# A change to a kernel

A Trainium2 kernel in raw Bass. Each change is traced through the code before it is run; then its result is given, and at the end why.

## The inputs

From the reference program:

~~~python
kernel_name = 'mk_adaln_ffn_d1_seqx_r4_36aad2'
~~~

The reference program's inputs, by name, type and shape:

~~~text
x: float32 [32, 64, 512]
itok_B_1_198: int32 [32]
L0_cond_weights: float32 [200, 64, 64]
L0_ffn_gate_W_packed: int32 [4096, 256]
L0_ffn_gate_scales: float32 [4096, 16]
L0_ffn_up_W_packed: int32 [4096, 256]
L0_ffn_up_scales: float32 [4096, 16]
L0_ffn_down_W_packed: int32 [512, 2048]
L0_ffn_down_scales: float32 [512, 128]
~~~

## The kernel

This version passes the check below.

~~~python
from contextlib import ExitStack
import concourse.bass as bass
from concourse import mybir
F32 = mybir.dt.float32
F16 = mybir.dt.float16
I32 = mybir.dt.int32
U16 = mybir.dt.uint16
U32 = mybir.dt.uint32
ALU = mybir.AluOpType
ACT = mybir.ActivationFunctionType
AX = mybir.AxisListType
P = 128
G = 4
R = 32
N = 512
LO_UP = 2.0 ** 11
H_EXP = 14
W_EXP = 12
INTER_EXP = -13
LEAST = 2.0 ** -100
EXP_BITS = 0x7F800000
GELU_C = 0.7978845608028654
GELU_A = 0.044715
CODE_MASK = 0x8E00
CODE_EXP = 14
def build(nc, x, itok, cond_w, gate_q, gate_s, up_q, up_s, down_q, down_s, out):
    B, C, H = x.shape
    SAMPLES, _, D = cond_w.shape
    MLP = gate_q.shape[0]
    TOK = B * D
    TG = TOK // N
    TT = TOK // P
    TPG = N // P
    KC = H // P
    SC = MLP // (2 * P)
    BG = 2 * G * KC
    BLK = 3 * BG
    PIECES = 6
    PB = BLK // PIECES
    PW = PB * R
    RING = TT // TPG
    SCALES = MLP * H // R // P
    HP = R // 2
    assert C == 64 and D == 64 and BG == 2 * H // R and TG == 4 and SC % 2 == 0
    ctx = ExitStack()
    with ctx:
        def sb(name, shape, dt):
            return ctx.enter_context(nc.sbuf_tensor(name, shape, dt))
        def sem(name):
            return ctx.enter_context(nc.semaphore(name))
        acc = sb("acc", [P, TT, H], F32)
        h_hi = sb("h_hi", [P, KC, TOK], F16)
        h_lo = sb("h_lo", [P, KC, TOK], F16)
        w_hi = sb("w_hi", [P, 2 * BLK, R], F16)
        w_lo = sb("w_lo", [P, 2 * BLK, R], F16)
        w_down_small = sb("w_down_small", [P, 2 * BG, R], F16)
        inter_hi = sb("inter_hi", [P, 2, 2, N], F16)
        inter_lo = sb("inter_lo", [P, 2, 2, N], F16)
        packed = sb("packed", [P, 2 * BLK, HP], I32)
        scales = sb("scales", [P, 2 * BLK], F32)
        shifted = sb("shifted", [P, 2, PB * HP], I32)
        codes = sb("codes", [P, 2, PB * HP], U16)
        w_row = sb("w_row", [P, PW], F32)
        w_col = sb("w_col", [P, 3, PW], F32)
        scale_now = sb("scale_now", [P, PB], F32)
        poly = sb("poly", [P, 2, N], F32)
        tanh = sb("tanh", [P, 2, N], F32)
        inter = sb("inter", [P, 2, N], F32)
        x_col = sb("x_col", [P, RING, 2, H], F32)
        h_full = sb("h_full", [P, KC, TOK], F32)
        all_scales = sb("all_scales", [P, 3, SCALES + 1], F32)
        w_max = sb("w_max", [P, 3], F32)
        w_top = sb("w_top", [P, 3], F32)
        w_factor = sb("w_factor", [P, 3], F32)
        h_max = sb("h_max", [P, TT // 2 + 1], F32)
        h_most = sb("h_most", [P, 1], F32)
        behind = sb("behind", [P, P], I32)
        identity = sb("identity", [P, P], F32)
        ones = sb("ones", [3, P], F32)
        w_largest = sb("w_largest", [3, 1], F32)
        w_diagonal = sb("w_diagonal", [3, 3], F32)
        h_largest = sb("h_largest", [1, 1], F32)
        h_top = sb("h_top", [P, 1], F32)
        h_factor = sb("h_factor", [P, 1], F32)
        gate_unit = sb("gate_unit", [P, 1], F32)
        down_unit = sb("down_unit", [P, 1], F32)
        h_square = sb("h_square", [P, 1], F32)
        w_product = sb("w_product", [P, 1], F32)
        mix = sb("mix", [P, TT, D], F32)
        mix_pair = sb("mix_pair", [P, TT, P // C, D], F32)
        who = sb("who", [P, B], I32)
        held = sb("held", [P, B], I32)
        chan = sb("chan", [P, TT], I32)
        row = sb("row", [P, TT], U32)
        bank = ctx.enter_context(nc.psum_tensor("bank", [P, 8, N], F32))
        rows_ps, all_ps = bank[:, 7, 0:P], bank[:, 7, P:P + 3]
        gate_ps = [bank[:, 0, :], bank[:, 2, :]]
        up_ps = [bank[:, 1, :], bank[:, 3, :]]
        x_loaded = [sem(f"x_loaded{t}") for t in range(TT // 2)]
        who_loaded = sem("who_loaded")
        chan_made = sem("chan_made")
        who_held = sem("who_held")
        row_made = sem("row_made")
        scales_loaded = sem("scales_loaded")
        least_set = sem("least_set")
        w_max_done = sem("w_max_done")
        behind_made = sem("behind_made")
        identity_made = sem("identity_made")
        w_max_turned = sem("w_max_turned")
        w_largest_done = sem("w_largest_done")
        w_diagonal_done = sem("w_diagonal_done")
        w_top_done = sem("w_top_done")
        w_power_done = sem("w_power_done")
        w_factor_done = sem("w_factor_done")
        h_full_done = sem("h_full_done")
        h_max_done = sem("h_max_done")
        h_most_done = sem("h_most_done")
        h_most_turned = sem("h_most_turned")
        h_largest_done = sem("h_largest_done")
        h_top_done = sem("h_top_done")
        h_power_done = sem("h_power_done")
        h_factor_done = sem("h_factor_done")
        unit_done = sem("unit_done")
        units_ready = sem("units_ready")
        w_small_done = sem("w_small_done")
        mix_cleared = sem("mix_cleared")
        mix_placed = sem("mix_placed")
        mix_loaded = [sem(f"mix_loaded{t}") for t in range(TT // 2)]
        packed_loaded = [[sem(f"packed_loaded{p}{k}") for k in range(3)] for p in range(2)]
        x_turned = sem("x_turned")
        h_ready = sem("h_ready")
        h_hi_done = sem("h_hi_done")
        h_scaled_done = sem("h_scaled_done")
        h_lo_done = sem("h_lo_done")
        shift_done = sem("shift_done")
        codes_done = sem("codes_done")
        scale_done = sem("scale_done")
        w_row_done = sem("w_row_done")
        w_col_done = sem("w_col_done")
        w_hi_done = sem("w_hi_done")
        w_lo_done = sem("w_lo_done")
        gate_ready = sem("gate_ready")
        up_ready = sem("up_ready")
        square_done = sem("square_done")
        poly_done = sem("poly_done")
        arg_done = sem("arg_done")
        tanh_done = sem("tanh_done")
        gelu_done = sem("gelu_done")
        inter_done = sem("inter_done")
        inter_hi_done = sem("inter_hi_done")
        inter_lo_done = sem("inter_lo_done")
        down_ready = sem("down_ready")
        acc_done = sem("acc_done")
        stored = sem("stored")
        x_tok = x.rearrange("(t b) c h -> t (b c) h", b=P // C)
        out_tok = out.rearrange("(t b) c h -> t (b c) h", b=P // C)
        LOADS = 2 * G
        def steps(eng, step):
            step(0, 0, 0, first=True)
            step(0, 0, 1, second=True)
            with eng.Fori(0, 2) as j:
                step(0, 1, j)
            with eng.Fori(1, SC // 2 - 1) as s:
                with eng.Fori(0, 2) as j:
                    step(s, 0, j)
                with eng.Fori(0, 2) as j:
                    step(s, 1, j)
            with eng.Fori(0, 2) as j:
                step(SC // 2 - 1, 0, j)
            with eng.Fori(0, 2) as j:
                step(SC // 2 - 1, 1, j, last=True)
        def number(s, par, j, q):
            return s * (2 * TG) + j * 2 + (par * TG + q)
        GATE, UP, DOWN = range(3)
        def stored_piece(t, slot, kind, half):
            if kind == DOWN:
                return t.rearrange("p (s n h o m) w -> p s n h o (m w)", s=2, n=3, h=2, o=1)[:, slot, kind, half]
            return t.rearrange("p (s n g c k) w -> p s n c g (k w)", s=2, n=3, c=2, k=KC)[:, slot, kind, half]
        def weight_piece(t, slot, kind, half):
            if kind == DOWN:
                return t.rearrange("p (s n h a k) r -> p s n h a k r", s=2, n=3, h=2, k=KC)[:, slot, kind, half]
            return t.rearrange("p (s n c k g) r -> p s n c g k r", s=2, n=3, c=2, k=KC)[:, slot, kind, half]
        def in_blocks(t):
            return t.rearrange("p (a k r) -> p a k r", k=KC, r=R)
        def piece(s, par, j, kind):
            return s * (2 * PIECES) + j * 3 + (par * PIECES + kind), par % 2, kind, j
        FIRST = [(0, 0, GATE, 0), (1, 0, UP, 0), (2, 0, GATE, 1), (3, 0, UP, 1),
                 (4, 0, DOWN, 0), (5, 0, DOWN, 1)]
        block = ctx.enter_context(nc.Block())
        @block.sync
        def _(sp):
            sp.dma_start(who[:, :], itok.rearrange("(o b) -> o b", o=1).to_broadcast([P, B])
                         ).then_inc(who_loaded, 16)
            def load(sc, par, kind):
                words, scale = ((gate_q, gate_s), (up_q, up_s), (down_q, down_s))[kind]
                rows = bass.ds(sc * (2 * P), 2 * P)
                blocks = slice(par * BLK + kind * BG, par * BLK + (kind + 1) * BG)
                run = 2 if kind == DOWN else KC
                for g in range(G):
                    to = slice(g * R, (g + 1) * R)
                    if kind == DOWN:
                        w_from = words[:, bass.ds(sc * (2 * G * HP) + g * 2 * HP, 2 * HP)]
                        s_from = scale[:, bass.ds(sc * (2 * G) + g * 2, 2)]
                    else:
                        w_from = words[rows, g * KC * HP:(g + 1) * KC * HP]
                        s_from = scale[rows, g * KC:(g + 1) * KC]
                    sp.dma_start(packed[to, blocks, :].rearrange("r (b k) w -> r b (k w)", k=run),
                                 w_from.rearrange("(b r) w -> r b w", r=R)).then_inc(packed_loaded[par][kind], 16)
                    sp.dma_start(scales[to, blocks].rearrange("r (b k) -> r b k", k=run),
                                 s_from.rearrange("(b r) k -> r b k", r=R)).then_inc(packed_loaded[par][kind], 16)
            def load_x(pair):
                tiles = slice(pair * 2, pair * 2 + 2)
                sp.dma_start(acc[:, tiles, :], x_tok[tiles].rearrange("t p h -> p t h")
                             ).then_inc(x_loaded[pair], 16)
            load_x(0)
            load_x(1)
            load_x(2)
            load(0, 0, GATE)
            load_x(3)
            load(0, 0, UP)
            for pair in range(4, TT // 2):
                sp.wait_ge(x_turned, (pair - 2) * 2)
                load_x(pair)
            load(0, 0, DOWN)
            for kind in (GATE, UP, DOWN):
                load(1, 1, kind)
            with sp.Fori(1, SC // 2) as s:
                for par in range(2):
                    sp.wait_ge(w_row_done, s * (2 * PIECES) - (1 - par) * PIECES)
                    for kind in (GATE, UP, DOWN):
                        load(s * 2 + par, par, kind)
            for t in range(TT):
                sp.wait_ge(acc_done, (SC - 1) * TT + t + 1)
                sp.dma_start(out_tok[t], acc[:, t, :]).then_inc(stored, 16)
            sp.wait_ge(stored, 16 * TT)
        @block.gpsimd
        def _(pool):
            for b in range(P // C):
                nc.gpsimd.iota(chan[b * C:(b + 1) * C, :], [[0, TT]], base=0,
                               channel_multiplier=1).then_inc(chan_made, 1)
            pool.wait_ge(chan_made, P // C)
            nc.gpsimd.iota(behind[:, :], [[1, P]], base=0, channel_multiplier=-1).then_inc(behind_made, 1)
            pool.wait_ge(row_made, 2)
            def gather(t):
                pool.indirect_dma_start(
                    out=mix[:, t, :], out_offset=None,
                    in_=cond_w.rearrange("s c d -> (s c) d"),
                    in_offset=bass.IndirectOffsetOnAxis(ap=row[:, t:t + 1], axis=0)
                ).then_inc(mix_loaded[t // 2], 16)
            def weights_lo(n, slot, kind, half):
                pool.wait_ge(w_hi_done, n + 1)
                nc.gpsimd.tensor_tensor(weight_piece(w_lo, slot, kind, half), in_blocks(w_col[:, kind, :]),
                                        weight_piece(w_hi, slot, kind, half),
                                        ALU.subtract).then_inc(w_lo_done, 1)
            def hidden_lo(t, kc):
                pool.wait_ge(h_scaled_done, (t - 1) * KC + kc + 1)
                part = (slice(None), kc, slice(t * N, (t + 1) * N))
                nc.gpsimd.tensor_tensor(h_lo[part], h_full[part], h_hi[part],
                                        ALU.subtract).then_inc(h_lo_done, 1)
            for t in range(TT):
                gather(t)
            weights_lo(*FIRST[0])
            weights_lo(*FIRST[1])
            pool.wait_ge(h_lo_done, KC)
            hidden_lo(1, 0)
            weights_lo(*FIRST[2])
            hidden_lo(1, 1)
            hidden_lo(1, 2)
            weights_lo(*FIRST[3])
            weights_lo(*FIRST[4])
            hidden_lo(1, 3)
            hidden_lo(2, 0)
            weights_lo(*FIRST[5])
            for kc in (1, 2, 3):
                hidden_lo(2, kc)
            for kc in range(KC):
                hidden_lo(3, kc)
            def step(s, par, j, first=False, second=False, last=False):
                if not last:
                    for kind in (GATE, UP, DOWN):
                        weights_lo(*piece(s, par + 1, j, kind))
            steps(pool, step)
        @block.scalar
        def _(act):
            for kind, scale in enumerate((gate_s, up_s, down_s)):
                act.dma_start(all_scales[:, kind, 0:SCALES],
                              scale.rearrange("(p n) k -> p (n k)", p=P)).then_inc(scales_loaded, 16)
            def turn_x(pair):
                act.wait_ge(x_loaded[pair], 16)
                if pair >= RING:
                    act.wait_ge(h_ready, pair - RING + 1)
                for i in range(2):
                    nc.scalar.activation(
                        x_col[:, pair % RING, i, :].rearrange("p (k g r) -> p g k r", k=KC, r=R),
                        acc[:, pair * 2 + i, :].rearrange("p (g k r) -> p g k r", k=KC, r=R),
                        ACT.Copy).then_inc(x_turned, 1)
            def keep_h(pair):
                act.wait_ge(h_ready, pair + 1)
                nc.scalar.activation(
                    h_full[:, :, pair * 2 * P:(pair + 1) * 2 * P].rearrange("p k (i t) -> p i k t", i=2),
                    bank[:, pair % 4 * 2:pair % 4 * 2 + 2, :].rearrange("p i (k t) -> p i k t", k=KC),
                    ACT.Copy).then_inc(h_full_done, 1)
            def weights_hi(n, slot, kind, half):
                act.wait_ge(w_col_done, n + 1)
                hi = weight_piece(w_hi, slot, kind, half)
                nc.scalar.activation(hi, in_blocks(w_col[:, kind, :]), ACT.Copy).then_inc(w_hi_done, 1)
                if kind == DOWN:
                    act.wait_ge(w_hi_done, n + 1)
                    nc.scalar.activation(
                        w_down_small[:, :, :].rearrange("p (s h a k) r -> p s h a k r", s=2, h=2, k=KC)[:, slot, half],
                        hi, ACT.Copy, scale=1.0 / LO_UP).then_inc(w_small_done, 1)
            def hidden_hi(t, kc):
                part = (slice(None), kc, slice(t * N, (t + 1) * N))
                nc.scalar.activation(h_hi[part], h_full[part], ACT.Copy,
                                     scale=h_factor[:, :]).then_inc(h_hi_done, 1)
                if t:
                    act.wait_ge(h_hi_done, t * KC + kc + 1)
                    nc.scalar.activation(h_full[part], h_full[part], ACT.Copy,
                                         scale=h_factor[:, :]).then_inc(h_scaled_done, 1)
            for pair in range(RING):
                turn_x(pair)
            for pair in range(TT // 2):
                keep_h(pair)
                if pair + RING < TT // 2:
                    turn_x(pair + RING)
                if pair == 2:
                    weights_hi(*FIRST[0])
            weights_hi(*FIRST[1])
            act.wait_ge(h_factor_done, 1)
            act.wait_ge(h_full_done, TT // 2)
            for kc in range(KC):
                hidden_hi(0, kc)
            hidden_hi(1, 0)
            weights_hi(*FIRST[2])
            hidden_hi(1, 1)
            hidden_hi(1, 2)
            weights_hi(*FIRST[3])
            left = {(0, 0): ([(1, 3)], [(2, 0)]), (0, 1): ([(2, 1)], [(2, 2), (2, 3)]),
                    (1, 0): ([(3, 0)], [(3, 1)]), (1, 1): ([(3, 2)], [(3, 3)])}
            act.wait_ge(units_ready, 1)
            def step(s, par, j, first=False, second=False, last=False):
                for q in range(2):
                    u = number(s, par, j, q)
                    for c in range(2):
                        act.wait_ge(gate_ready, u * 2 + (c + 1))
                        nc.scalar.activation(poly[:, c, :], gate_ps[c], ACT.Square,
                                             scale=gate_unit[:, :]).then_inc(square_done, 1)
                        if first and q == 0:
                            weights_hi(*FIRST[4 + c])
                        elif first:
                            weights_hi(*piece(s, par + 1, j, UP if c else GATE))
                        elif c == 1 and not last:
                            weights_hi(*piece(s, par + 1, j, DOWN if q else GATE))
                        act.wait_ge(arg_done, u * 2 + (c + 1))
                        nc.scalar.activation(tanh[:, c, :], tanh[:, c, :], ACT.Tanh).then_inc(tanh_done, 1)
                        if first:
                            for chunk in left[q, c][0]:
                                hidden_hi(*chunk)
                        act.wait_ge(inter_done, u * 2 + (c + 1))
                        if not first:
                            act.wait_ge(down_ready, u * TPG - TPG)
                        nc.scalar.activation(inter_hi[:, q, c, :], inter[:, c, :], ACT.Copy,
                                             scale=1.0 / LO_UP).then_inc(inter_hi_done, 1)
                        if first:
                            for chunk in left[q, c][1]:
                                hidden_hi(*chunk)
                    if first and q:
                        weights_hi(*piece(s, par + 1, j, DOWN))
                    elif not (first or last) and q == 0:
                        weights_hi(*piece(s, par + 1, j, UP))
            steps(act, step)
        @block.vector
        def _(dve):
            nc.vector.memset(mix_pair[:, :, :, :], 0.0).then_inc(mix_cleared, 1)
            dve.wait_ge(who_loaded, 16)
            nc.vector.tensor_scalar(held[:, :], who[:, :], 0.0, float(SAMPLES - 1), ALU.max,
                                    ALU.min).then_inc(who_held, 1)
            dve.wait_ge(who_held, 1)
            dve.wait_ge(chan_made, P // C)
            for b in range(P // C):
                half = slice(b * C, (b + 1) * C)
                nc.vector.scalar_tensor_tensor(row[half, :], held[half, :].rearrange("p (t b) -> p b t", b=P // C)[:, b],
                                               float(C), chan[half, :], ALU.mult, ALU.add).then_inc(row_made, 1)
            nc.vector.memset(all_scales[:, :, SCALES:], LEAST).then_inc(least_set, 1)
            nc.vector.memset(h_max[:, TT // 2:], LEAST).then_inc(least_set, 1)
            nc.vector.memset(ones[:, :], 1.0).then_inc(identity_made, 1)
            dve.wait_ge(behind_made, 1)
            nc.vector.tensor_scalar(identity[:, :], behind[:, :], 0.0, None, ALU.is_equal).then_inc(identity_made, 1)
            def unpack(n, slot, kind, half, loads):
                dve.wait_ge(packed_loaded[slot][kind], loads * (16 * LOADS))
                runs = 1 if kind == DOWN else G
                for t in range(2):
                    nc.vector.tensor_scalar(shifted[:, t, :].rearrange("p (a w) -> p a w", a=runs),
                                            stored_piece(packed, slot, kind, half), 28 - 4 * t, 3,
                                            ALU.logical_shift_left,
                                            ALU.arith_shift_right).then_inc(shift_done, 1)
            def mask(n, slot, kind, half):
                dve.wait_ge(shift_done, n * 2 + 2)
                nc.vector.tensor_scalar(codes[:, :, :],
                                        shifted[:, :, :].bitcast(U16).rearrange("p t (w e) -> p t w e", e=2)[:, :, :, 1],
                                        CODE_MASK, None, ALU.bitwise_and).then_inc(codes_done, 1)
                runs = 1 if kind == DOWN else G
                nc.vector.tensor_scalar(scale_now[:, :].rearrange("p (a k) -> p a k", a=runs),
                                        stored_piece(scales[:, :].unsqueeze(2), slot, kind, half),
                                        w_factor[:, kind:kind + 1], None, ALU.mult).then_inc(scale_done, 1)
            def scale(n, slot, kind, half):
                dve.wait_ge(codes_done, n + 1)
                dve.wait_ge(scale_done, n + 1)
                nc.vector.tensor_tensor(
                    w_row[:, :].rearrange("p (b i t) -> p t b i", t=2, i=HP),
                    codes[:, :, :].bitcast(F16).rearrange("p t (b i) -> p t b i", i=HP),
                    scale_now[:, :].unsqueeze(1).unsqueeze(3).to_broadcast([P, 2, PB, HP]),
                    ALU.mult).then_inc(w_row_done, 1)
            def turn(n, slot, kind, half, before=3):
                dve.wait_ge(w_row_done, n + 1)
                if before:
                    dve.wait_ge(w_lo_done, n - (before - 1))
                nc.vector.transpose(w_col[:, kind, :], w_row[:, :]).then_inc(w_col_done, 1)
            def first_piece(p, before=0):
                unpack(*p, 1)
                mask(*p)
                scale(*p)
                turn(*p, before)
            def largest_h(pair):
                dve.wait_ge(h_full_done, pair + 1)
                nc.vector.tensor_reduce(h_max[:, pair:pair + 1], h_full[:, :, pair * 2 * P:(pair + 1) * 2 * P],
                                        AX.XY, ALU.max, apply_absolute_value=True).then_inc(h_max_done, 1)
            def power(top, n, done):
                nc.vector.tensor_scalar(top[:, :].bitcast(I32), all_ps[:, 0:n].bitcast(I32), EXP_BITS, None,
                                        ALU.bitwise_and).then_inc(done, 1)
                dve.wait_ge(done, 1)
            def inverse(out, top, exp, done):
                nc.vector.tensor_scalar(out[:, :].bitcast(I32), top[:, :].bitcast(I32), -1.0,
                                        float((254 + exp) << 23), ALU.mult, ALU.add).then_inc(done, 1)
            def hidden_lo():
                for kc in range(KC):
                    part = (slice(None), kc, slice(0, N))
                    dve.wait_ge(h_hi_done, kc + 1)
                    nc.vector.scalar_tensor_tensor(h_lo[part], h_full[part], h_factor[:, :], h_hi[part],
                                                   ALU.mult, ALU.subtract).then_inc(h_lo_done, 1)
            def place_mix(pair):
                dve.wait_ge(mix_loaded[pair], 16 * 2)
                for b in range(P // C):
                    part = (slice(b * C, (b + 1) * C), slice(pair * 2, pair * 2 + 2))
                    nc.vector.tensor_copy(mix_pair[part + (b,)], mix[part]).then_inc(mix_placed, 1)
            dve.wait_ge(mix_cleared, 1)
            dve.wait_ge(scales_loaded, 16 * 3)
            dve.wait_ge(least_set, 2)
            nc.vector.tensor_reduce(w_max[:, :], all_scales[:, :, :], AX.X, ALU.max,
                                    apply_absolute_value=True).then_inc(w_max_done, 1)
            dve.wait_ge(w_max_turned, 1)
            nc.vector.tensor_reduce(w_largest[:, :], rows_ps[0:3], AX.X, ALU.max).then_inc(w_largest_done, 1)
            dve.wait_ge(w_largest_done, 1)
            nc.vector.tensor_scalar(w_diagonal[:, :], identity[0:3, 0:3], w_largest[:, :], None,
                                    ALU.mult).then_inc(w_diagonal_done, 1)
            place_mix(0)
            dve.wait_ge(w_top_done, 1)
            power(w_top, 3, w_power_done)
            inverse(w_factor, w_top, W_EXP + CODE_EXP, w_factor_done)
            dve.wait_ge(w_factor_done, 1)
            unpack(*FIRST[0], 1)
            mask(*FIRST[0])
            scale(*FIRST[0])
            place_mix(1)
            turn(*FIRST[0], 0)
            place_mix(2)
            first_piece(FIRST[1])
            for pair in range(3, TT // 2):
                place_mix(pair)
                if pair == 6:
                    unpack(*FIRST[2], 1)
                    mask(*FIRST[2])
                largest_h(pair - 3)
            for pair in range(TT // 2 - 3, TT // 2):
                largest_h(pair)
            dve.wait_ge(h_max_done, TT // 2)
            nc.vector.tensor_reduce(h_most[:, :], h_max[:, :], AX.X, ALU.max).then_inc(h_most_done, 1)
            nc.vector.tensor_scalar(w_product[:, :], w_top[:, 0:1], w_top[:, 1:2], w_top[:, 2:3],
                                    ALU.mult, ALU.mult).then_inc(unit_done, 1)
            scale(*FIRST[2])
            dve.wait_ge(h_most_turned, 1)
            nc.vector.tensor_reduce(h_largest[:, :], rows_ps[0:1], AX.X, ALU.max).then_inc(h_largest_done, 1)
            turn(*FIRST[2], 2)
            dve.wait_ge(h_top_done, 1)
            power(h_top, 1, h_power_done)
            inverse(h_factor, h_top, H_EXP, h_factor_done)
            nc.vector.tensor_scalar(gate_unit[:, :], h_top[:, :], w_top[:, 0:1], 2.0 ** -(H_EXP + W_EXP),
                                    ALU.mult, ALU.mult).then_inc(unit_done, 1)
            nc.vector.tensor_scalar(h_square[:, :], h_top[:, :], h_top[:, :], 2.0 ** -(INTER_EXP + W_EXP),
                                    ALU.mult, ALU.mult).then_inc(unit_done, 1)
            dve.wait_ge(unit_done, 3)
            nc.vector.tensor_tensor(down_unit[:, :], h_square[:, :], w_product[:, :], ALU.mult).then_inc(units_ready, 1)
            unpack(*FIRST[3], 1)
            dve.wait_ge(h_factor_done, 1)
            dve.wait_ge(units_ready, 1)
            hidden_lo()
            mask(*FIRST[3])
            scale(*FIRST[3])
            turn(*FIRST[3], 2)
            first_piece(FIRST[4])
            def gelu(n, c):
                dve.wait_ge(square_done, n)
                nc.vector.tensor_scalar(poly[:, c, :], poly[:, c, :], GELU_C * GELU_A, GELU_C,
                                        ALU.mult, ALU.add).then_inc(poly_done, 1)
                dve.wait_ge(poly_done, n)
                nc.vector.scalar_tensor_tensor(tanh[:, c, :], gate_ps[c], gate_unit[:, :], poly[:, c, :],
                                               ALU.mult, ALU.mult).then_inc(arg_done, 1)
                dve.wait_ge(tanh_done, n)
                nc.vector.scalar_tensor_tensor(tanh[:, c, :], tanh[:, c, :], 1.0, gate_ps[c],
                                               ALU.add, ALU.mult).then_inc(gelu_done, 1)
                dve.wait_ge(gelu_done, n)
                dve.wait_ge(up_ready, n)
                nc.vector.scalar_tensor_tensor(
                    inter[:, c, :], tanh[:, c, :], 0.5 * LO_UP * 2.0 ** (INTER_EXP - 2 * (H_EXP + W_EXP)),
                    up_ps[c], ALU.mult, ALU.mult).then_inc(inter_done, 1)
            def split_lo(n, q, c):
                dve.wait_ge(inter_hi_done, n)
                nc.vector.scalar_tensor_tensor(inter_lo[:, q, c, :], inter_hi[:, q, c, :], -LO_UP, inter[:, c, :],
                                               ALU.mult, ALU.add).then_inc(inter_lo_done, 1)
            def add_down(done, group, half):
                for i in (2 * half, 2 * half + 1):
                    dve.wait_ge(down_ready, done + (i + 1))
                    tile = acc[:, bass.ds(group * TPG + i, 1), :].rearrange("p o h -> p (o h)")
                    nc.vector.scalar_tensor_tensor(tile, bank[:, 4 + i, :], down_unit[:, :], tile,
                                                   ALU.mult, ALU.add).then_inc(acc_done, 1)
            def step(s, par, j, first=False, second=False, last=False):
                for q in range(2):
                    u = number(s, par, j, q)
                    group = j * 2 if q else j * -2 + 3
                    p, p_up = piece(s, par + 1, j, DOWN if q else GATE), piece(s, par + 1, j, UP)
                    loads = s + ((par + 1) // 2 + 1)
                    if first:
                        gelu(u * 2 + 1, 0)
                        split_lo(u * 2 + 1, q, 0)
                        if q:
                            add_down(u * TPG - TPG, group, 0)
                            first_piece(piece(s, par + 1, j, UP), 3)
                        else:
                            first_piece(FIRST[5], 1)
                        gelu(u * 2 + 2, 1)
                        split_lo(u * 2 + 2, q, 1)
                        if q:
                            first_piece(piece(s, par + 1, j, DOWN), 3)
                            add_down(u * TPG - TPG, group, 1)
                        else:
                            first_piece(piece(s, par + 1, j, GATE), 3)
                        continue
                    if not last:
                        unpack(*p, loads)
                    gelu(u * 2 + 1, 0)
                    if not last:
                        mask(*p)
                    split_lo(u * 2 + 1, q, 0)
                    add_down(u * TPG - TPG, group, 0)
                    if not last:
                        scale(*p)
                        turn(*p)
                        if q == 0:
                            unpack(*p_up, loads)
                    gelu(u * 2 + 2, 1)
                    if not last and q == 0:
                        mask(*p_up)
                    split_lo(u * 2 + 2, q, 1)
                    if not last and q == 0:
                        scale(*p_up)
                        turn(*p_up)
                    add_down(u * TPG - TPG, group, 1)
            steps(dve, step)
            add_down((SC * TG - 1) * TPG, TG - 1, 0)
            add_down((SC * TG - 1) * TPG, TG - 1, 1)
        @block.tensor
        def _(pe):
            def for_all(maxima, n, made, turned, top, top_made, done):
                pe.wait_ge(made, 1)
                nc.tensor.matmul(rows_ps[0:n], maxima[:, :], identity[:, :], start=True, stop=True).then_inc(turned, 1)
                pe.wait_ge(top_made, 1)
                nc.tensor.matmul(all_ps[:, 0:n], ones[0:n, :], top[:, :], start=True, stop=True).then_inc(done, 1)
            pe.wait_ge(identity_made, 2)
            for_all(w_max, 3, w_max_done, w_max_turned, w_diagonal, w_diagonal_done, w_top_done)
            for pair in range(TT // 2):
                pe.wait_ge(mix_placed, (pair + 1) * (P // C))
                if pair == 3:
                    pe.wait_ge(w_power_done, 1)
                if pair >= 4:
                    pe.wait_ge(h_full_done, pair - 3)
                for i in range(2):
                    pe.wait_ge(x_turned, pair * 2 + i + 1)
                    for kc in range(KC):
                        last = nc.tensor.matmul(
                            bank[:, pair % 4 * 2 + i, kc * P:(kc + 1) * P],
                            x_col[:, pair % RING, i, kc * P:(kc + 1) * P],
                            mix_pair[:, pair * 2 + i, :, :].rearrange("p b d -> p (b d)"),
                            start=True, stop=True)
                last.then_inc(h_ready, 1)
            pe.wait_ge(h_full_done, TT // 2)
            for_all(h_most, 1, h_most_done, h_most_turned, h_largest, h_largest_done, h_top_done)
            def thrice(ps, terms, h_before=None):
                for n, (a_hi, a_lo, b_hi, b_lo, b_hi_for_lo) in enumerate(terms):
                    if h_before is not None:
                        pe.wait_ge(h_lo_done, h_before + n + 1)
                    nc.tensor.matmul(ps, a_hi, b_hi, start=(n == 0), stop=False)
                    nc.tensor.matmul(ps, a_hi, b_lo, start=False, stop=False)
                    last = nc.tensor.matmul(ps, a_lo, b_hi_for_lo, start=False, stop=(n == len(terms) - 1))
                return last
            def gate_up(par, group, c, h_before=None):
                tokens = bass.ds(group * N, N)
                for n, (ps, ready) in enumerate(((gate_ps[c], gate_ready), (up_ps[c], up_ready))):
                    w = [v[:, :, :].rearrange("p (s n c k g) r -> p s n c k (g r)", s=2, n=3, c=2,
                                              k=KC)[:, par, n, c] for v in (w_hi, w_lo)]
                    thrice(ps, [(w[0][:, kc], w[1][:, kc], h_hi[:, kc, tokens], h_lo[:, kc, tokens],
                                 h_hi[:, kc, tokens]) for kc in range(KC)],
                           h_before if n == 0 else None).then_inc(ready, 1)
            def down(slot, q, half, freed):
                w = [v[:, :, :].rearrange("p (s n b c) r -> p s n c b r", s=2, n=3, c=2)[:, slot, DOWN]
                     for v in (w_hi, w_lo)]
                small = w_down_small[:, :, :].rearrange("p (s b c) r -> p s c b r", s=2, c=2)[:, slot]
                for i in (2 * half, 2 * half + 1):
                    if freed is not None:
                        pe.wait_ge(acc_done, freed + (i + 1))
                    tile = slice(i * P, (i + 1) * P)
                    thrice(bank[:, 4 + i, :],
                           [(inter_hi[:, q, c, tile], inter_lo[:, q, c, tile], w[0][:, c], w[1][:, c], small[:, c])
                            for c in range(2)]).then_inc(down_ready, 1)
            def step(s, par, j, first=False, second=False, last=False):
                for q in range(2):
                    u = number(s, par, j, q)
                    slot = par if q else (j if par else j * -1 + 1)
                    freed = None if first else u * TPG - 2 * TPG
                    follows = not (first and q == 0)
                    pe.wait_ge(w_lo_done, s * (2 * PIECES) + (par * PIECES + 2))
                    if follows:
                        pe.wait_ge(inter_done, u * 2 - 1)
                    gate_up(par, j * 2 + q, 0, (j * 2 + q) * KC if first or second else None)
                    if follows:
                        pe.wait_ge(inter_lo_done, u * 2)
                        if q:
                            pe.wait_ge(w_lo_done, s * (2 * PIECES) + (par + 1) * PIECES)
                            pe.wait_ge(w_small_done, s * 4 + (par + 1) * 2)
                        down(slot, 1 - q, 0, freed)
                        pe.wait_ge(inter_done, u * 2)
                    pe.wait_ge(w_lo_done, s * (2 * PIECES) + (par * PIECES + (4 if first else 5)))
                    gate_up(par, j * 2 + q, 1)
                    if follows:
                        down(slot, 1 - q, 1, freed)
            steps(pe, step)
            pe.wait_ge(inter_lo_done, SC * TG * 2)
            down(1, 1, 0, (SC * TG - 2) * TPG)
            down(1, 1, 1, (SC * TG - 2) * TPG)
_INS = ['x', 'itok_B_1_198', 'L0_cond_weights', 'L0_ffn_gate_W_packed', 'L0_ffn_gate_scales',
        'L0_ffn_up_W_packed', 'L0_ffn_up_scales', 'L0_ffn_down_W_packed', 'L0_ffn_down_scales']
def kernel(**inputs):
    import numpy as np
    import concourse.bacc as bacc
    from concourse.bass_utils import run_bass_kernel_spmd as run
    nc = bacc.Bacc("TRN2", target_bir_lowering=False, num_devices=1)
    arrays, args = {}, []
    for name in _INS:
        a = np.ascontiguousarray(inputs[name])
        arrays[name] = a
        args.append(nc.dram_tensor(name, a.shape, mybir.dt.from_np(a.dtype), kind="ExternalInput").ap())
    out = nc.dram_tensor("out", arrays['x'].shape, F32, kind="ExternalOutput").ap()
    build(nc, *args, out)
    return run(nc, [arrays], core_ids=[0]).results[0]["out"]
~~~

## The check

Each version is built for the chip and then run in the instruction-level simulator with its race detector on. The run must end, and the outputs must be finite and agree with the reference within bounds. A version can fail by a data race, a semaphore race, a deadlock, NaN or inf, wrong values, a read of memory that it has not written, or a refusal by the build. The simulator fills memory that was never written with NaN and refuses most reads of bytes that still belong to an earlier tile. The race detector takes semaphore waits and drains, with what follows from them, as order. Queue order serves between TensorE's matmuls and transposes, except in the row-tile case below; on another engine it does not order a compute instruction's write after an earlier compute instruction's read, whatever the distance. It also counts as data races, when nothing orders them, two engines on one PSUM bank and 32-partition quadrant, reads included; two matmuls from different row tiles of one tiling mode into one bank and quadrant; and two Pool instructions in which different Q7 cores both read or both write the same 16 partitions, the cores being counted from each operand's start partition. A wait on an engine's compute instruction covers its earlier compute instructions. Most reads of SBUF or PSUM bytes last written under another tensor's name are refused, padding included.

## Change 1, to the kernel above

~~~diff
--- before.py
+++ after.py
@@ -570,12 +570,16 @@
             add_down((SC * TG - 1) * TPG, TG - 1, 1)
         @block.tensor
         def _(pe):
+            def warm(count):
+                for _ in range(count):
+                    nc.tensor.matmul(rows_ps, identity[:, :], identity[:, :], start=True, stop=True)
             def for_all(maxima, n, made, turned, top, top_made, done):
                 pe.wait_ge(made, 1)
                 nc.tensor.matmul(rows_ps[0:n], maxima[:, :], identity[:, :], start=True, stop=True).then_inc(turned, 1)
                 pe.wait_ge(top_made, 1)
                 nc.tensor.matmul(all_ps[:, 0:n], ones[0:n, :], top[:, :], start=True, stop=True).then_inc(done, 1)
             pe.wait_ge(identity_made, 2)
+            warm(14)
             for_all(w_max, 3, w_max_done, w_max_turned, w_diagonal, w_diagonal_done, w_top_done)
             for pair in range(TT // 2):
                 pe.wait_ge(mix_placed, (pair + 1) * (P // C))
@@ -593,7 +597,9 @@
                             start=True, stop=True)
                 last.then_inc(h_ready, 1)
             pe.wait_ge(h_full_done, TT // 2)
+            warm(14)
             for_all(h_most, 1, h_most_done, h_most_turned, h_largest, h_largest_done, h_top_done)
+            warm(14)
             def thrice(ps, terms, h_before=None):
                 for n, (a_hi, a_lo, b_hi, b_lo, b_hi_for_lo) in enumerate(terms):
                     if h_before is not None:
~~~

### Trace

1. The hunks in order.
 - Hunk 1 defines `warm(count)`: `count` fp32 matmuls into `rows_ps`, which is `bank[:, 7, 0:P]`, with `identity` as both operands. They have no wait and no increment.
 - Hunk 1 also calls `warm(14)` after `pe.wait_ge(identity_made, 2)`, before the w_max `for_all`.
 - Hunk 2 calls `warm(14)` after `pe.wait_ge(h_full_done, TT // 2)`, before the h_most `for_all`.
 - Hunk 2 calls `warm(14)` again directly after that `for_all`. All three calls touch PSUM bank 7, partitions 0-127, columns 0-127. No semaphore or allocation is added.

2. Operand legality of `warm`. `identity` is an SBUF tensor [128,128] F32, and the output is 128 fp32 columns, 512 bytes, inside one 2 KiB bank. Stationary and moving shapes agree: K=128, M=128, N=128. `start=True, stop=True` makes each matmul its own group. The operands are legal for TensorE.

3. First call: is `identity` written? `identity_made` gets one increment from `memset(ones...)` and one from the `is_equal` into `identity`. Those are its only two increments, so a value of 2 means both have completed. Every element of `identity` is written from `behind`, which DVE reads after `behind_made`. The read closes.

4. First call: does anyone else hold bank 7? TOK = 4*512 = 2048, so TT = 16 and TT // 2 = 8 pairs. The first ScalarE read of bank 7 is in `keep_h(3)`, gated by `h_ready` 4, which comes later in PE order. The first DVE read is `w_largest` from `rows_ps[0:3]`, after `w_max_turned`. That increment sits on the `for_all` matmul issued after the warm matmuls, and the Trainium skill's TensorE page states that MATMULs complete in program order. That matmul overwrites rows 0-2 with `start=True`, so `w_largest` sees the w_max rows. No fault here.

5. Second call: who used bank 7 before it? Pairs 3 and 7 write banks 6 and 7, since `pair % 4 * 2 + i` gives 6 and 7. Their reader is `keep_h`, which increments `h_full_done`; a wait for 8 covers `keep_h(7)` and the earlier ones.
 The early DVE reads were `w_largest`, followed by `w_diagonal_done`, and `power(w_top, 3, w_power_done)`, which PE waits for at pair 3. Bank 7 therefore has no open reader. `largest_h` and the h_most reduction read only SBUF. The next bank 7 reader, `h_largest`, waits on `h_most_turned`, from a matmul after this call. This call closes.

6. Third call. Immediately before it, in PE order:
 `pe.wait_ge(top_made, 1)` with `h_largest_done`, then the matmul into `all_ps[:, 0:1]` with `.then_inc(done, 1)` on `h_top_done`.
 The `h_largest` read of `rows_ps[0:1]` is finished, because `h_largest_done` is its own increment. The other reader is DVE:
 `dve.wait_ge(h_top_done, 1)`, then `power(h_top, 1, h_power_done)`, which reads `all_ps[:, 0:1].bitcast(I32)`.
 `all_ps` is `bank[:, 7, P:P + 3]`, so DVE reads bank 7 at column 128 on all 128 partitions, all four quadrants.

7. Is there an order between that DVE read and the 14 warm writes? The warm matmuls are issued with no wait after the `h_top_done` matmul. `h_top_done` orders the DVE read after that matmul only; it says nothing about the following ones. The read's completion signal is `h_power_done`, and its only waiter is DVE itself, inside `power`. PE has no wait on it here. Could a later DVE signal order them? PE's next waits, `w_lo_done` and `h_lo_done` in `step`, come after the warm matmuls in the queue, so they cannot hold them back.

8. Do disjoint columns save it? The columns differ: 0-127 against 128. The values of `all_ps` are not overwritten, and `start=True` clears only bits, not data. The Trainium skill's PSUM page, however, says that collisions go by bank and quadrant rather than by address, and that TensorE writes with VectorE reads collide even at disjoint columns. The check counts it likewise. The pair is unordered on all four quadrants.

9. Remaining places. The main loop's `gate_ps` and `up_ps` use banks 0-3 and its down products use banks 4-7. `down` with `i` = 3 writes bank 7 far later, behind `w_lo_done`, `h_lo_done` and `inter_done`, which follow `power` through `h_factor`, so the unchanged code stays ordered there. No wait is removed and no count shifts, so no deadlock or semaphore race arises.

10. The first two calls are ordered. The third puts TensorE writes in bank 7 with nothing ordering them against DVE's `power(h_top, ...)` read of the same bank. This is missing order on every schedule, so the forecast is a data race of the PSUM bank kind.

Verdict before the run: it fails with a data race (chance of passing: 3 in 100).

### Result

The version failed with a data race.

~~~text
PsumBankConflict: PSUM bank conflict (core 0): DVE READ(bank) and the earlier PE WRITE(bank) both use PSUM bank 7, partitions 0-31, and nothing orders them: the earlier instruction is PE instruction #105 and engine DVE is only synchronized with PE instructions through #96.
Prior Instruction I-3093 :  PE Matmult out=[dt.float32@bank_set+3584:[[4096, 128], [1, 128]]] in=[dt.float32@identity_set:[[128, 128], [1, 128]], dt.float32@identity_set:[[128, 128], [1, 128]]] start_tensor_calc=True stop_tensor_calc=True tile_size=(128, 128) tile_position=(0, 0) 
Current Instruction I-1418 : DVE TensorScalarPtr wait:S[h_top_done]>=1 out=[dt.int32@h_top_set:[[1, 128], [1, 1]]] in=[dt.int32@bank_set+3712:[[4096, 128], [1, 1]], 2139095040] op0=AluOpType.bitwise_and reverse0=False op1=AluOpType.bypass reverse1=False apply_transpose=False is_tensor_scalar_addr=False is_scalar_tensor_tensor=False is_tensor_tensor_scan=False negate_second_output=False  update:S[h_power_done]++1
~~~

## Trying a fix

Steps 6 to 8 found it: PE instruction #105, a `warm` matmul at `bank` offset 3584, is unordered with DVE's `h_top` read at 3712, synchronized only through #96. The third `warm(14)` needs a wait on that read's completion, `h_power_done`.

~~~diff
--- before.py
+++ after.py
@@ -600,4 +600,5 @@
             warm(14)
             for_all(h_most, 1, h_most_done, h_most_turned, h_largest, h_largest_done, h_top_done)
+            pe.wait_ge(h_power_done, 1)
             warm(14)
             def thrice(ps, terms, h_before=None):
~~~

`h_power_done` gets its single increment from the `power` read of bank 7, so all 14 matmuls come after it. DVE reaches that read with `h_top_done`, already issued by PE, and `w_lo_done` at 1 from Pool, neither of which needs later PE work, so no deadlock is expected. The first two calls stay ordered, and no count changes. A hidden second bank conflict is the small remaining risk. Chance of passing: 96 in 100.

The patched version passed the check.

The run confirms that PE waiting on `h_power_done` before the third `warm(14)` closes the conflict and causes no deadlock; the patched version was not run on a chip. The patch cures the fault and keeps all three calls. It gives up the overlap of those 14 matmuls with DVE's `turn(*FIRST[2], 2)`, where that is still running, and with the read itself.

## Why change 1 failed

The check and the PSUM page of the Trainium skill both go by bank and 32-partition quadrant. A semaphore on one matmul orders a reader after that matmul, not before the matmuls queued behind it. Before the change, PE's next write to this bank came in `down`, behind the first `h_lo_done` wait, which follows `power` through `h_factor`.

A chip is exposed too: the Trainium skill reports `PSUM_COLLISION`, with status 1004 and wrong data for colliding readers, when such accesses overlap. This kernel on a chip: not run.

The trace in hindsight. The forecast was right. Step 7 decided it, by finding that only DVE waits on `h_power_done`; step 8 added that disjoint columns do not help. The message reports partitions 0-31, one of the four quadrants that step 6 names. Steps 4 and 5 hold against the code, and the patched version, which keeps the first two calls as they were, passed. Step 9 holds in that the old waits protected the read before the change.

To carry over. When matmuls without waits are added after a matmul whose semaphore releases another engine's PSUM read, check that no added output shares the bank and a quadrant of that read, even at other columns, unless PE first waits for the read to finish or for something that follows it.
